# A change to a kernel

A Trainium2 kernel in raw Bass. Each change is traced through the code before it is run; then its result is given, and at the end why.

## The inputs

The reference program's inputs, by name, type and shape:

~~~text
x: float32 [64, 32, 512]
cond_128: float32 [64, 128]
fside_S_0: float32 [32]
L0_cond_W0: float32 [128, 128]
L0_cond_b0: float32 [128]
L0_cond_W1: float32 [128, 128]
L0_cond_b1: float32 [128]
L0_cond_W2: float32 [128, 8]
L0_cond_b2: float32 [8]
L0_cond_weight: float32 [8, 32, 32, 1]
L0_cond_bias_k: float32 [8, 32]
L0_attn_in_proj_w: float32 [10304, 512]
L0_attn_conv_weight: float32 [6144, 4]
L0_attn_conv_bias: float32 [6144]
L0_attn_dt_bias: float32 [64]
L0_attn_A_log: float32 [64]
L0_attn_D: float32 [64]
L0_attn_norm_weight: float32 [4096]
L0_attn_out_proj_w: float32 [512, 4096]
L0_cond2_weight: float32 [32, 8, 9]
L0_cond2_c_weight: float32 [32, 128]
L0_ffn_weight: float32 [512, 512]
L0_ffn_bias: float32 [512]
L0_ffn_centroids: float32 [64, 512]
L0_ffn_assignments: int32 [512]
~~~

## The kernel

This version passes the check below. Parts that the changes do not touch are left out, as marked.

~~~python
from contextlib import ExitStack
import concourse.bass as bass
from concourse import mybir
from concourse.alu_op_type import AluOpType as ALU
F32 = mybir.dt.float32
FR = mybir.dt.float32r
I32 = mybir.dt.int32
ACT = mybir.ActivationFunctionType
AX = mybir.AxisListType
NT = 16
NS = 32
XP = 520
RW = 3
RO = 2
C_ID, C_U, C_GM, C_WM, C_ONE, C_R, C_V, C_B4, C_T16, C_IOTA, C_END = 0, 128, 256, 384, 512, 640, 768, 800, 804, 820, 821
P_CW, P_CB, P_D, P_NW, P_B0, P_B1, P_DTB, P_AL, P_FS, P_END = 0, 192, 240, 272, 304, 305, 306, 307, 308, 309
ATANH = (0.3333333366025886, 0.19999853166420317, 0.14296178984803795, 0.10853288028800023, 0.11612164156967222)
GELU_IN = 128 + 128 + 64 + 8
class Queue:
    def __init__(self, book, step=1):
        self.items, self.book = [], book
    def wait(self, kind, key):
        self.items.append(("wait", kind, key))
    def op(self, fn, kind=None, key=None, step=1):
        if kind is not None:
            events = self.book.setdefault(kind, {})
            assert key not in events, (kind, key)
            events[key] = (len(events) + 1) * step
        self.items.append(("op", fn, kind, step))
    def emit(self, eng, sems):
        seen = {}
        for it in self.items:
            if it[0] == "wait":
                v = self.book[it[1]][it[2]]
                if seen.get(it[1], 0) < v:
                    eng.wait_ge(sems[it[1]], v)
                    seen[it[1]] = v
            else:
                ins = it[1](eng)
                if it[2] is not None:
                    ins.then_inc(sems[it[2]], it[3])
def adaln_attn_ffn_kernel(nc, x, emb, gin, b2, wbank, biask, w_in, w_dt, w_out, prm, cst, cw4, ctxw,
                          w_ffn, b_ffn, asg, x2s, out):
    ctx = ExitStack()
    with ctx:
        def sb(name, shape, dt=F32):
            return ctx.enter_context(nc.sbuf_tensor(name, shape, dt))
        acc = sb("acc", [128, NT, XP])
# ... lines 49 to 52 left out
        oh = sb("oh", [128, 4, 512], FR)
        ol = sb("ol", [128, 4, 512], FR)
        yh = sb("yh", [128, 2, 512], FR)
        yl = sb("yl", [128, 2, 512], FR)
# ... lines 57 to 89 left out
        C = sb("C", [128, C_END])
        P = sb("P", [128, P_END])
        AW = sb("AW", [128, NT, 32])
# ... lines 93 to 102 left out
        PS = ctx.enter_context(nc.psum_tensor("PS", [128, 8, 512], F32))
        PP, PT, PG, PY, PO = (0, 1, 4), 2, 3, (5, 6), (7, 7, 5, 6)
        SEG = (7, 6)
        book = {}
        pe, act, dve, pool, sp = (Queue(book) for _ in range(5))
# ... lines 108 to 111 left out
        def bc(a, *shape):
            return a.to_broadcast(list(shape))
# ... lines 114 to 121 left out
        for T in range(4):
# ... lines 123 to 132 left out
        def load_w(u, m):
            q = 10 * u + m
            if q >= RW:
                qq = q - RW
                sp.wait("w_lo", (qq // 10, qq % 10))
                sp.wait("w_hi", (qq // 10, qq % 10))
            sp.op(lambda e: e.dma_start(rw[:, q % RW, :], w_in[(10 * (u % 8) + m)]), f"ld_w{q % RW}", (u, m), 16)
        def load_o(u, j):
            q = 4 * u + j
            if q >= RO:
                qq = q - RO
                sp.wait("o_lo", (qq // 4, qq % 4))
                sp.wait("o_hi", (qq // 4, qq % 4))
            sp.op(lambda e: e.dma_start(ro[:, q % RO, :], w_out[4 * (u % 8) + j]), f"ld_o{q % RO}", (u, j), 16)
        def split_w_hi(u, m):
            q = 10 * u + m
            act.wait(f"ld_w{q % RW}", (u, m))
            if u >= 1:
                act.wait("proj", (2 * u - 1, m))
            act.op(lambda e: e.copy(wh[:, m, :], rw[:, q % RW, :]), "w_hi", (u, m))
        def split_w_lo(u, m):
            q = 10 * u + m
            pool.wait("w_hi", (u, m))
            pool.op(lambda e: e.tensor_tensor(wl[:, m, :], rw[:, q % RW, :], f(wh[:, m, :]), ALU.subtract), "w_lo", (u, m))
        def split_o_hi(u, j):
            q, c = 4 * u + j, P_NW + 4 * (u % 8) + j
            act.wait(f"ld_o{q % RO}", (u, j))
            if u >= 1:
                act.wait("O", (2 * u - 1, 3))
            act.op(lambda e: e.mul(oh[:, j, :], ro[:, q % RO, :], P[:, c:c + 1]), "o_hi", (u, j))
        def split_o_lo(u, j):
            q, c = 4 * u + j, P_NW + 4 * (u % 8) + j
            dve.wait("o_hi", (u, j))
            dve.op(lambda e: e.scalar_tensor_tensor(out=ol[:, j, :], in0=ro[:, q % RO, :], scalar=P[:, c:c + 1],
                                                    in1=f(oh[:, j, :]), op0=ALU.mult, op1=ALU.subtract), "o_lo", (u, j))
# ... lines 168 to 171 left out
        def keep_busy(times):
            pe.wait("ones", 0)
            for _ in range(times):
                pe.op(lambda e: e.matmul(PS[:, SEG[0], :], yh[:, 0, 0:128], yh[:, 0, :], start=True, stop=True))
# ... lines 176 to 201 left out
        dve.op(lambda e: e.tensor_tensor(lg, PS[0:64, PT, 0:8], b2t, ALU.add), "sx", 0)
        dve.wait("sx", 0)
        dve.op(lambda e: e.tensor_reduce(nm1, lg, AX.X, ALU.max, negate=True), "sx", 1)
        act.wait("sx", 1)
        act.op(lambda e: e.activation(eb, lg, ACT.Exp, bias=nm1, accum_out=sm1), "sxe", 0)
        dve.wait("sxe", 0)
        dve.op(lambda e: e.reciprocal(rc1, sm1), "sx", 2)
        dve.wait("sx", 2)
        dve.op(lambda e: e.tensor_scalar(att, eb, rc1, None, ALU.mult), "sx", 3)
        dve.wait("sx", 3)
        attx = cb[0:64, 1, 0:128].rearrange("p (t k) -> p t k", t=16)
        dve.op(lambda e: e.tensor_tensor(attx, bc(att.rearrange("p (o k) -> p o k", o=1), 64, 16, 8),
                                         bc(C[0:64, C_T16:C_T16 + 16].rearrange("p (t o) -> p t o", o=1), 64, 16, 8),
                                         ALU.mult), "sx", 4)
        keep_busy(6)
        pe.wait("sx", 4)
        pe.wait("ld_bk", 0)
        pe.op(lambda e: e.matmul(PS[:, PY[0], 0:128], C[0:64, C_R:C_R + 128], cb[0:64, 1, 0:128], start=True, stop=True), "mix", 0)
# ... lines 220 to 229 left out
        def mixing_weights_pool(c):
            pool.wait("mx", 0)
            pool.wait("ld_wb", 0)
            tmp = big[:, 1024 * c:1024 * c + 1024].rearrange("p (t o k) -> p t o k", t=4, o=32)
            pool.op(lambda e: e.tensor_tensor(
                tmp, bc(attr[:, 4 * c:4 * c + 4, :].rearrange("p t (o k) -> p t o k", o=1), 128, 4, 32, 8),
                bc(wb.rearrange("p (u o) k -> p u o k", u=1), 128, 4, 32, 8), ALU.mult), "mxp", (c, 8))
            for k in (4, 2, 1):
                dst = tmp[:, :, :, 0:k] if k > 1 else AW[:, 4 * c:4 * c + 4, :].rearrange("p t (o k) -> p t o k", k=1)
                pool.wait("mxp", (c, 2 * k))
                pool.op(lambda e, k=k, dst=dst: e.tensor_tensor(dst, tmp[:, :, :, 0:k], tmp[:, :, :, k:2 * k], ALU.add),
                        "mxp", (c, k))
        def mixing_weights_part(T, c):
            n = c - T
            attp = PS[:, PY[0], 0:128].rearrange("p (t k) -> p t k", t=16)
            tmp = big[:, 256 * T:256 * c].rearrange("p (t o k) -> p t o k", t=n, o=32)
            dve.op(lambda e: e.tensor_tensor(
                tmp, bc(attp[:, T:c, :].rearrange("p t (o k) -> p t o k", o=1), 128, n, 32, 8),
                bc(wb.rearrange("p (u o) k -> p u o k", u=1), 128, n, 32, 8), ALU.mult), "mxt", T)
            dve.wait("mxt", T)
            dve.op(lambda e: e.tensor_reduce(AW[:, T:c, :], tmp, AX.X, ALU.add), "awt", T)
        def bias_split():
            dve.wait("mix", 2)
            dve.op(lambda e: e.tensor_copy(agbh, PS[0:64, PG, 64:96]), "mx", 2)
            dve.wait("mx", 2)
            dve.op(lambda e: e.tensor_tensor(agbl, PS[0:64, PG, 64:96], f(agbh), ALU.subtract), "mx", 3)
# ... lines 256 to 271 left out
        def dt_weights():
            act.wait("ld_wd", 0)
            act.op(lambda e: e.copy(wdh[:, :], cb[:, 0, 0:256]), "wd", 0)
            dve.wait("wd", 0)
            dve.op(lambda e: e.tensor_tensor(wdl[:, :], cb[:, 0, 0:256], f(wdh[:, :]), ALU.subtract), "wdl", 0)
        def decay_rates():
            dve.wait("ld_p", 0)
            dve.op(lambda e: e.tensor_scalar(s4[:, 0:1], P[:, P_AL:P_AL + 1], 80.0, None, ALU.min), "al", 0)
            act.wait("al", 0)
            act.op(lambda e: e.activation(s4[:, 1:2], s4[:, 0:1], ACT.Exp), "rate", 0)
            dve.wait("rate", 0)
            dve.op(lambda e: e.tensor_scalar(scol[:, :], s4[:, 1:2], -1.0, None, ALU.mult), "al", 1)
        def X_bank(T):
            return (PT, PO[0], PY[1], PP[2], PY[0], PO[0], PY[1], PY[0])[T] if T < 8 else PT
# ... lines 286 to 315 left out
        def X_split(T, dst_h=None):
            a = 128 * (T % 8)
            src = PS[:, X_bank(T), :].rearrange("p (k t) -> p k t", k=4)
            act.wait("X", T)
            act.op(lambda e: e.copy(xh[:, :, a:a + 128], src), "xh", T)
            dve.wait("xh", T)
            dve.op(lambda e: e.tensor_tensor(xl[:, :, a:a + 128], src, f(xh[:, :, a:a + 128]), ALU.subtract), "xl", T)
        def D_bank(b):
            return PT if b == 0 else PY[0]
        def D_pe(b, free):
# ... lines 326 to 332 left out
            for k in range(4):
                for w, v in ((wdh, xh), (wdh, xl), (wdl, xh)):
                    fn = lambda e, k=k, w=w, v=v, n=n: e.matmul(PS[0:64, D_bank(b), :], w[:, 64 * k:64 * k + 64],
                                                                v[:, k, a:a + 512], start=(n == 0), stop=(n == 11))
                    pe.op(fn, "D", b) if n == 11 else pe.op(fn)
                    n += 1
        def D_chain(b):
            d, x = PS[:, D_bank(b), 0:256], PS[:, D_bank(b), 256:512]
            bias = P[0:64, P_DTB:P_DTB + 1]
            count = [0]
            def step(fn):
                if count[0]:
                    dve.wait("dch", (b, count[0] - 1))
                dve.op(fn, "dch", (b, count[0]))
                count[0] += 1
            def first():
# ... lines 349 to 360 left out
                dve.wait("de", b)
                step(lambda e: e.tensor_scalar(da[:, :], x, 2.0, None, ALU.add))
            def plus_max():
                dve.wait("dre", (b, 0))
                step(lambda e: e.scalar_tensor_tensor(out=dr[:, :], in0=dr[:, :], scalar=2.0, in1=d, op0=ALU.mult, op1=ALU.add))
            def last():
                dve.wait("al", 1)
                dve.wait("dch", (b, count[0] - 1))
                dve.op(lambda e: e.tensor_scalar(da[:, :], dr[:, :], scol[:, :], -120.0, ALU.mult, ALU.max), "dsp", b)
            fns = [lambda e: e.reciprocal(dr[:, :], da[:, :]),
                   lambda e: e.tensor_tensor(da[:, :], x, dr[:, :], ALU.mult),
                   lambda e: e.tensor_tensor(x, da[:, :], da[:, :], ALU.mult),
                   lambda e: e.tensor_scalar(dr[:, :], x, ATANH[4], None, ALU.mult)]
            fns += [lambda e, c=c: e.scalar_tensor_tensor(out=dr[:, :], in0=dr[:, :], scalar=c, in1=x, op0=ALU.add, op1=ALU.mult)
                    for c in ATANH[3:0:-1]]
            fns.append(lambda e: e.scalar_tensor_tensor(out=x, in0=dr[:, :], scalar=ATANH[0], in1=x, op0=ALU.add, op1=ALU.mult))
            fns.append(lambda e: e.scalar_tensor_tensor(out=dr[:, :], in0=x, scalar=1.0, in1=da[:, :], op0=ALU.add, op1=ALU.mult))
            return [first] + [lambda fn=fn: step(fn) for fn in fns] + [plus_max, last]
        def DT_pe(b, free):
            pe.wait("dsp", b)
            for w in free:
                pe.wait(*w)
            for i, src in enumerate((dr[:, 0:128], dr[:, 128:256], da[:, 0:128], da[:, 128:256])):
                fn = lambda e, i=i, src=src: e.transpose(PS[:, SEG[0], 128 * i:128 * i + 128], src, ident)
                pe.op(fn, "DT", b) if i == 3 else pe.op(fn)
        def DT_split(b):
            a = 4 * (b % 2)
            turned = lambda t: t[:, a:a + 4, :].rearrange("p (r i) c -> p i r c", r=2)
            dt, av_ = (PS[:, SEG[0], k:k + 256].rearrange("p (i r c) -> p i r c", i=2, r=2) for k in (0, 256))
            act.wait("DT", b)
            act.op(lambda e: e.copy(turned(dtt), dt), "dtt", b)
            act.op(lambda e: e.copy(turned(ah), av_), "ah", b)
            dve.wait("ah", b)
            dve.op(lambda e: e.tensor_tensor(turned(al), av_, f(turned(ah)), ALU.subtract), "alo", b)
        shared = [("mx", 3)]
        def who(n):
            return n // 16, (n % 16) // 2, n % 2
        def proj(n, m):
            half, g, tb = who(n)
# ... lines 400 to 403 left out
            if q >= 3:
# ... lines 405 to 407 left out
                else:
                    pe.wait("ev", (pn, pm_))
            elif q == 2:
                pe.wait("xl", 3)
            bank = PP[q % 3]
            i = 0
            for k in range(4):
                for w, v in ((wh, xh), (wh, xl), (wl, xh)):
                    fn = lambda e, k=k, w=w, v=v, i=i: e.matmul(PS[:, bank, :], w[:, m, 128 * k:128 * k + 128],
                                                                v[:, k, a:a + 512], start=(i == 0), stop=(i == 11))
                    pe.op(fn, "proj", (n, m)) if i == 11 else pe.op(fn)
                    i += 1
        def evac(n, m):
            half, g, tb = who(n)
            q = 10 * n + m
            bank = PP[q % 3]
            act.wait("proj", (n, m))
            if m < 6:
# ... lines 426 to 433 left out
                if z == 1 or z == 0:
                    act.wait("wdl", 0)
                act.op(lambda e: e.activation(cb[:, z % 2, :], PS[:, bank, :], ACT.Identity, bias=P[:, P_CB + c:P_CB + c + 1],
                                              scale=P[:, P_CW + 4 * c + 3:P_CW + 4 * c + 4]), "ev", (n, m))
            else:
                act.wait(*(("yg", (n - 1, 3)) if n >= 1 else ("mxp", (3, 1))))
                act.op(lambda e: e.activation(gate[:, m - 6, :], PS[:, bank, :], ACT.Silu), "ev", (n, m))
        def taps(n, m):
            half, g, tb = who(n)
            z, c = 6 * n + m, 6 * g + m
            cv = cb[:, z % 2, :].rearrange("p (s t) -> p s t", t=32)
            pv = PS[:, PP[(10 * n + m) % 3], :].rearrange("p (s t) -> p s t", t=32)
            dve.wait("ev", (n, m))
            for i, d in enumerate((1, 2, 3)):
                w = P[:, P_CW + 4 * c + 3 - d:P_CW + 4 * c + 4 - d]
                dve.op(lambda e, d=d, w=w: e.scalar_tensor_tensor(out=cv[:, :, d:32], in0=pv[:, :, 0:32 - d], scalar=w,
                                                                  in1=cv[:, :, d:32], op0=ALU.mult, op1=ALU.add),
                       "tap", (n, m, i))
                if i < 2:
# ... lines 453 to 468 left out
        def xsd_op(n, j):
            half, g, tb = who(n)
            act.wait("silu", (n, 2 + j))
            act.wait(*(("y", (n - 1, 3)) if n >= 1 else ("mxp", (3, 1))))
            c = P_D + 4 * g + j
            act.op(lambda e: e.mul(xsd[:, j, :], xs[:, j, :], P[:, c:c + 1]), "xsd", (n, j))
        def av(n):
            half, g, tb = who(n)
            b = 2 * half + tb
            pool.wait("dtt", b)
            pool.wait("ah", b)
            pool.wait("alo", b)
            if n >= 1:
                pool.wait("O", (n - 1, 3))
            for src, dst, kind in ((ah, avh, "avh"), (al, avl, "avl")):
                pool.op(lambda e, src=src, dst=dst: e.tensor_tensor(
                    dst.rearrange("p (i h t) -> p i h t", i=4, h=8),
                    bc(f(src[:, 4 * tb:4 * tb + 4, 8 * g:8 * g + 8]).rearrange("p i (h o) -> p i h o", o=1), 128, 4, 8, 32),
                    bc(C[:, C_V:C_V + 32].rearrange("p (a b t) -> p a b t", a=1, b=1), 128, 4, 8, 32), ALU.mult), kind, n)
        def seg(n):
            pe.wait("avh", n)
# ... lines 490 to 493 left out
            for r in range(2):
                if n >= 1:
                    pe.wait("acc", (n - 1, 1 + 2 * r))
                else:
                    pe.wait("xl", 5 + r)
                pe.op(lambda e, r=r: e.matmul(PS[:, SEG[r], :], uf[:, :], avh[:, 512 * r:512 * r + 512], start=True, stop=False))
                pe.op(lambda e, r=r: e.matmul(PS[:, SEG[r], :], uf[:, :], avl[:, 512 * r:512 * r + 512], start=False, stop=True),
                      "seg", (n, r))
        def expo(n):
            for r in range(2):
                act.wait("seg", (n, r))
                if n >= 1:
                    act.wait("M", (n - 1, 3))
                act.op(lambda e, r=r: e.activation(Lt[:, 512 * r:512 * r + 512], PS[:, SEG[r], :], ACT.Exp), "L", (n, r))
        def A(n, i):
# ... lines 509 to 517 left out
            for j in range(4):
                fn = lambda e, j=j: e.transpose(PS[:, PT, 128 * j:128 * j + 128], xs[:, j, a:a + 128], ident)
                pe.op(fn, "T", (n, i)) if j == 3 else pe.op(fn)
            pe.wait(*shared[0])
            shared[0] = ("Gm", (n, i))
            pe.op(lambda e: e.matmul(PS[:, PG, 128 * (i % 2):128 * (i % 2) + 128], Bs[:, a:a + 128], Cs[:, a:a + 128],
                                     start=True, stop=True), "G", (n, i))
        def A_dve(n, i):
            half, g, tb = who(n)
# ... lines 527 to 531 left out
            dve.op(lambda e: e.tensor_tensor(
                dtx[:, r, :].rearrange("p (h c) -> p h c", h=8), PS[:, PT, :].rearrange("p (h c) -> p h c", h=8),
                bc(dtt[:, 4 * tb + i, 8 * g:8 * g + 8].rearrange("p (h o) -> p h o", o=1), 128, 8, 64), ALU.mult), "dtx", (n, i))
            dve.wait("G", (n, i))
            if z >= 2:
                dve.wait("M", divmod(z - 2, 4))
            dve.op(lambda e: e.tensor_tensor(gmt[:, r, :], PS[:, PG, 128 * r:128 * r + 128], C[:, C_GM:C_GM + 128], ALU.mult),
                   "Gm", (n, i))
        def M_dve(n, i):
            r = i % 2
            if i >= 2 or n >= 1:
                dve.wait("Y", divmod(4 * n + i - 2, 4))
            dve.wait("L", (n, i // 2))
            dve.wait("Gm", (n, i))
            dve.op(lambda e: e.tensor_tensor(
                Mb[:, r], bc(Lt[:, 256 * i:256 * i + 256].rearrange("p (h o t) -> p h o t", h=8, o=1), 128, 8, 4, 32),
                bc(gmt[:, r, :].rearrange("p (o q t) -> p o q t", o=1, q=4), 128, 8, 4, 32), ALU.mult), "M", (n, i))
        def Y(n, i):
            z, r = 4 * n + i, i % 2
            pe.wait("M", (n, i))
            pe.wait("dtx", (n, i))
            if i >= 2:
                pe.wait("y", (n, i - 2))
            elif i == 1:
                pe.wait("L", (n, 1))
            elif n >= 1:
                pe.wait("acc", (n - 1, 2))
            if i == 0 and n in block_at:
                pe.wait("dsp", block_at[n])
            for h in range(8):
                c = 64 * (h % 2)
                fn = lambda e, h=h, c=c: e.matmul(PS[c:c + 64, PY[r], 128 * (h // 2):128 * (h // 2) + 128],
                                                  dtx[:, r, 64 * h:64 * h + 64], Mb[:, r, h], start=True, stop=True)
                pe.op(fn, "Y", (n, i)) if h == 7 else pe.op(fn)
        def y_dve(n, i):
            z, r, a = 4 * n + i, i % 2, 128 * i
# ... lines 568 to 577 left out
            dve.op(lambda e: e.tensor_tensor(y[:, r, :].rearrange("p (j t) -> p j t", j=4),
                                             PS[:, PY[r], :].rearrange("p (j t) -> p j t", j=4),
                                             xsd[:, :, a:a + 128], ALU.add), "y", (n, i))
            dve.wait("y", (n, i))
            for m in range(6, 10):
                dve.wait("ev", (n, m))
            if z >= 1:
                dve.wait("yl", divmod(z - 1, 4))
            dve.op(lambda e: e.tensor_tensor(yg[:, :].rearrange("p (j t) -> p j t", j=4),
                                             y[:, r, :].rearrange("p (j t) -> p j t", j=4),
                                             gate[:, :, a:a + 128], ALU.mult), "yg", (n, i))
        def y_act(n, i):
            z, r = 4 * n + i, i % 2
# ... lines 591 to 598 left out
            if z >= 2:
                act.wait("O", divmod(z - 2, 4))
            act.op(lambda e: e.copy(yh[:, r, :], yg[:, :]), "yh", (n, i))
        def y_pool(n, i):
            z, r = 4 * n + i, i % 2
            pool.wait("yq", (n, i))
            if z >= 1:
                pool.wait("ys2", divmod(z - 1, 4))
            pool.op(lambda e: e.tensor_tensor(ysum[:, :], yq[:, 0:256], yq[:, 256:512], ALU.add), "ys1", (n, i))
            pool.wait("ys1", (n, i))
            if z >= 2:
                pool.wait("S", divmod(z - 2, 4))
            pool.op(lambda e: e.tensor_tensor(yss[:, r, :], ysum[:, 0:128], ysum[:, 128:256], ALU.add), "ys2", (n, i))
            pool.wait("yh", (n, i))
            pool.op(lambda e: e.tensor_tensor(yl[:, r, :], yg[:, :], f(yh[:, r, :]), ALU.subtract), "yl", (n, i))
        def S(n, i):
            z, r = 4 * n + i, i % 2
            pe.wait("ys2", (n, i))
            pe.wait(*shared[0])
            shared[0] = ("var", (n, i))
            pe.op(lambda e: e.matmul(PS[:, PG, 256 + 128 * r:384 + 128 * r], yss[:, r, :], C[:, C_ONE:C_ONE + 128],
                                     start=True, stop=True), "S", (n, i))
        def rstd_dve(n, i):
            z, r = 4 * n + i, i % 2
            dve.wait("S", (n, i))
            if z >= 4:
                dve.wait("rs", divmod(z - 4, 4))
            dve.op(lambda e: e.tensor_scalar(vr[:, i:i + 1], PS[:, PG, 256 + 128 * r:257 + 128 * r], 1.0 / 512.0, 1e-5,
                                             ALU.mult, ALU.add), "var", (n, i))
        def rstd_pool(n, i):
            z = 4 * n + i
            pool.wait("var", (n, i))
            pool.wait("mh", 0)
            if z >= 4:
                pool.wait("acc", divmod(z - 4, 4))
            pool.op(lambda e: e.tensor_tensor(rs[:, i:i + 1], vr[:, i:i + 1], mh[:, 0:1], ALU.pow), "rs", (n, i))
        def O(n, i):
            z, r, u = 4 * n + i, i % 2, n // 2
            pe.wait("yh", (n, i))
            pe.wait("yl", (n, i))
            pe.wait("o_lo", (u, 3))
            if i == 0:
                pe.wait("L", (n, 0))
            elif i == 1:
                pe.wait("acc", (n, 0))
            else:
                pe.wait("y", (n, i))
            if i == 0 and n in block_at:
                pe.wait("ah", block_at[n])
                pe.wait("alo", block_at[n])
            q = 0
            for j in range(4):
                for v, w in ((yh, oh), (yh, ol), (yl, oh)):
                    fn = lambda e, j=j, v=v, w=w, q=q: e.matmul(PS[:, PO[i], :], v[:, r, 128 * j:128 * j + 128], w[:, j, :],
                                                                start=(q == 0), stop=(q == 11))
                    pe.op(fn, "O", (n, i)) if q == 11 else pe.op(fn)
                    q += 1
        def add_out(n, i):
            half, g, tb = who(n)
            T, r = 8 * half + 4 * tb + i, i % 2
            dve.wait("O", (n, i))
            dve.wait("rs", (n, i))
            dve.wait("X", T)
            if n >= 2 and g >= 1:
                dve.wait("acc", (n - 2, i))
            dve.op(lambda e: e.scalar_tensor_tensor(out=acc[:, T, 4:516], in0=PS[:, PO[i], :], scalar=rs[:, i:i + 1],
                                                    in1=acc[:, T, 4:516], op0=ALU.mult, op1=ALU.add), "acc", (n, i))
        dve.wait("ld_wb", 0)
        dve.wait("mx", 0)
# ... lines 668 to 672 left out
        for T in range(4):
            if T < 3:
                X_dve(T + 1)
            X_pe(T, [("mx", 1)] if T else [("sx", 0)])
            X_split(T)
            split_w_hi(0, T)
# ... lines 679 to 686 left out
        def X_tile(T, n):
            free = [{4: ("cxm", 0), 5: ("xl", 1), 6: ("xl", 2), 7: ("xl", 4)}.get(T, ("xl", T - 1))]
            if n >= 1:
                free.append(("dtx", (n - 1, 3)))
            X_pe(T, free)
            X_split(T)
        def stage(n):
# ... lines 694 to 696 left out
            for m in range(10 if real else 7):
                lag = 1
                if b is not None and 0 <= m - lag <= 3:
                    X_dve(4 * b + m - lag)
                if prev:
                    when = dict(O=(1, 3, 4, 5), rstd=(2, 4, 5, 6), acc=(2, 4, 5, 6)) if real else dict(O=(1, 2, 3, 4), rstd=(2, 3, 4, 5),
                                                                                                   acc=(2, 3, 4, 5))
                    at = lambda kind: [i for i in range(4) if when[kind][i] == m]
                    for i in at("rstd"):
                        rstd_dve(n - 1, i)
# ... lines 707 to 711 left out
                    if m <= 1:
                        A_dve(n - 1, m + 2)
                        M_dve(n - 1, m + 2)
                    for i in at("acc"):
                        add_out(n - 1, i)
                if real:
# ... lines 718 to 732 left out
                if real:
                    proj(n, m)
                    if n == 0 and m == 0:
                        D_pe(0, [("xl", 0)])
                    evac(n, m)
                    if n == 0 and m < 6:
                        split_w_hi(0, m + 4)
                        split_w_lo(0, m + 4)
# ... lines 741 to 747 left out
                    if m in (7, 8):
                        xsd_op(n, m - 5)
                    if n % 2 == 0 and 5 <= m <= 8:
                        split_o_hi(n // 2, m - 5)
                    if n % 2 == 0 and m >= 6:
                        split_o_lo(n // 2, m - 6)
                    if n % 2 == 1 and n < NS - 1:
                        split_w_hi(n // 2 + 1, m)
                        split_w_lo(n // 2 + 1, m)
                if n == 0 and m in (2, 3):
                    mixing_weights_pool(m)
                if n == 0 and m == 5:
                    DT_pe(0, [("xl", 5)])
                    DT_split(0)
                if b is not None:
                    if 1 <= m - lag <= 4:
                        X_tile(4 * b + m - 1 - lag, n)
                    if m == 6:
                        D_pe(b, [("acc", (n - 1, 2))] if n >= 1 else [("xl", 7)])
                        chain.extend(D_chain(b))
                if prev:
# ... lines 769 to 774 left out
                if real:
# ... lines 776 to 778 left out
                    if m >= 7:
                        A(n, m - 7)
                    if m == 9:
                        Y(n, 0)
                        Y(n, 1)
                        if b is not None:
                            DT_pe(b, [("L", (n, 0))])
                            DT_split(b)
                if prev and m == 0:
                    A(n - 1, 3)
                if n == NS:
                    if m == 4:
                        one_hot()
                    if m <= 3:
                        weights2(m)
                    if m >= 2:
                        second(m - 2)
        end_n = NS - 1
        def last_acc(T):
            return ("acc", (16 * (T // 8) + 14 + (T // 4) % 2, T % 4))
        def store_x2(T):
            sp.wait(*last_acc(T))
            sp.wait("pad", 1)
            sp.op(lambda e: e.dma_start(x2s[T], acc[:, T, :]), f"sx{T // 4}", T, 16)
        def G_of(T):
            w = (wh, wl)[(T % 4) // 2][:, :, :].rearrange("p a b -> p (a b)").bitcast(F32)
            return w[:, 2068 * (T % 2):2068 * (T % 2) + 2068].rearrange("p (b c) -> p b c", b=4)
        def load_G(T):
            sp.wait(f"sx{T // 4}", 4 * (T // 4) + 3)
            if T < 4:
                sp.wait("proj", (end_n, 4 if T % 2 == 0 else 8))
            else:
                sp.wait("cv", T - 4)
            for j in range(4):
                src = bass.AP(x2s.tensor, T * 128 * XP + j, [[XP, 32], [32 * XP, 4], [1, 517]])
                sp.op(lambda e, j=j, src=src: e.dma_start(G_of(T)[32 * j:32 * j + 32], src), f"ld_G{T % 4}", (T, j), 16)
        xhf = xh[:, :, :].rearrange("p a b -> p (a b)")
        xlf = xl[:, :, :].rearrange("p a b -> p (a b)")
        fh = xhf[:, 0:2304].rearrange("p (k c) -> p k c", k=4)
        fl = xlf[:, 0:2304].rearrange("p (k c) -> p k c", k=4)
        rwf = rw[:, :, :].rearrange("p a b -> p (a b)")
        rof = ro[:, :, :].rearrange("p a b -> p (a b)")
        raws = (rwf[:, 0:576], rwf[:, 576:1152], rof[:, 0:576], rwf[:, 0:576])
        bB = pb[:, :]
        asi, asf, ohf = xs[0:64, 2, :].bitcast(I32), xs[0:64, 3, :], Lt[0:64, 0:512]
        def x3_slot(f32r, T):
            return f32r[:, 2304 + 512 * (T % 3):2816 + 512 * (T % 3)]
        for u in range(16):
            if u == 0:
                for m in range(early, 10):
                    load_w(0, m)
            for j in range(4):
                load_o(u, j)
            if u < 15:
                for m in range(10):
                    load_w(u + 1, m)
            if u == 8:
                for T in range(8):
                    store_x2(T)
        sp.wait("w_lo", (15, 9))
        for k in (0, 1):
            sp.op(lambda e, k=k: e.dma_start(raws[k], w_ffn[k]), f"ld_f{k}", 0, 16)
        sp.wait("o_lo", (15, 3))
        sp.op(lambda e: e.dma_start(raws[2], w_ffn[2]), "ld_f2", 0, 16)
        load_G(0)
        load_G(2)
        load_G(1)
        load_G(3)
        sp.wait("fl", 0)
        sp.op(lambda e: e.dma_start(raws[3], w_ffn[3]), "ld_f3", 0, 16)
        sp.wait("silu", (end_n, 5))
        sp.op(lambda e: e.dma_start(bB, b_ffn), "ld_bf", 0, 16)
        sp.wait("T", (end_n, 3))
        for j in range(4):
            sp.wait("xsd", (end_n, j))
        sp.op(lambda e: e.dma_start(asi, asg), "ld_as", 0, 16)
        for T in range(8, 12):
            store_x2(T)
        def weights2(k):
            act.wait(f"ld_f{k}", 0)
            act.wait("proj", (end_n, 9))
            act.op(lambda e: e.copy(fh[:, k, :], raws[k]), "fh", k)
            pool.wait("fh", k)
            pool.op(lambda e: e.tensor_tensor(fl[:, k, :], raws[k], f(fh[:, k, :]), ALU.subtract), "fl", k)
        def one_hot():
            dve.wait("ld_as", 0)
            dve.op(lambda e: e.tensor_copy(asf, asi), "oh0", 0)
            dve.wait("oh0", 0)
            dve.wait("M", (end_n, 3))
            dve.op(lambda e: e.tensor_scalar(ohf, asf, C[0:64, C_IOTA:C_IOTA + 1], None, ALU.is_equal), "oh1", 0)
            dve.op(lambda e: e.memset(pmx[:, :], 0.0), "pm", -1)
        spots = [big[:, 2048 + 512 * T:2560 + 512 * T] for T in range(14)] + [dtx[:, 0, :], dtx[:, 1, :]]
        qs = sb("qs", [128, NT])
        def conv2(T):
            bank = PP[T % 2]
            pe.wait(f"ld_G{T % 4}", (T, 3))
            if T >= 2:
                pe.wait("x3", T - 2)
            else:
                pe.wait("ev", (end_n, 8 + T))
            G = G_of(T)
            for q, off in enumerate((0, 4, 5)):
                for b in range(4):
                    fn = lambda e, q=q, b=b, off=off: e.matmul(PS[32 * b:32 * b + 32, bank, :], w4[:, q, :],
                                                               G[:, b, off:off + 512], start=(q == 0), stop=(q == 2))
                    pe.op(fn, "cv", T) if (q == 2 and b == 3) else pe.op(fn)
        def x3_act(T):
            act.wait("cv", T)
            if T >= 2:
                act.wait("xt", T - 2)
            else:
                act.wait("T", (end_n, 3))
            act.op(lambda e: e.activation(xs[:, T % 2, :], PS[:, PP[T % 2], :], ACT.Identity, bias=cxb[:, T:T + 1]), "x3", T)
        def turn(T):
            pe.wait("x3", T)
            if T >= 1:
                pe.wait("x3l", T - 1)
            else:
                pe.wait("dtx", (end_n, 3))
            for k in range(4):
                fn = lambda e, k=k: e.transpose(PS[:, PT, 128 * k:128 * k + 128], xs[:, T % 2, 128 * k:128 * k + 128], ident)
                pe.op(fn, "xt", T) if k == 3 else pe.op(fn)
        def x3_split(T):
            act.wait("xt", T)
            if T >= 3:
                act.wait("ff", T - 3)
            act.op(lambda e: e.copy(x3_slot(xhf, T), PS[:, PT, :]), "x3h", T)
            dve.wait("x3h", T)
            dve.op(lambda e: e.tensor_tensor(x3_slot(xlf, T), PS[:, PT, :], f(x3_slot(xhf, T)), ALU.subtract), "x3l", T)
        FB = ((SEG[0], PP[2]), PY)
        def ffn(T):
            banks = FB[T % 2]
            pe.wait("x3l", T)
            pe.wait("fl", 3)
            if T >= 2:
                pe.wait("dn", (T - 2, 1))
            else:
                pe.wait("acc", (end_n, 1) if T == 0 else (end_n, 3))
            for c in range(2):
                q = 0
                for k in range(4):
                    for v, w in ((xhf, fh), (xhf, fl), (xlf, fh)):
                        fn = lambda e, k=k, v=v, w=w, q=q, c=c: e.matmul(
                            PS[:, banks[c], 0:288], x3_slot(v, T)[:, 128 * k:128 * k + 128],
                            w[:, k, 288 * c:288 * c + 288], start=(q == 0), stop=(q == 11))
                        pe.op(fn, "ff", T) if (q == 11 and c == 1) else pe.op(fn)
                        q += 1
        def ffn_ops(T):
            r = T % 2
            banks = FB[r]
            lgt = PS[:, banks[1], 224:288]
            nm, sx, rc = s4[:, 2 + r:3 + r], s4[:, 4 + r:5 + r], s4[:, 6 + r:7 + r]
            d = spots[T]
            dve.wait("ff", T)
            if T >= 1:
                dve.wait("fn", T - 1)
                dve.wait("q", T - 1)
            dve.op(lambda e: e.tensor_reduce(s4[:, 0:1], lgt, AX.X, ALU.max), "fm", T)
            dve.wait("fm", T)
            dve.op(lambda e: e.tensor_scalar(nm, s4[:, 0:1], -10.0, None, ALU.mult), "fn", T)
            act.wait("fn", T)
            if T >= 2:
                act.wait("pm", T - 2)
                act.wait("qm", T - 2)
            act.op(lambda e: e.activation(ex[:, r, :], lgt, ACT.Exp, bias=nm, scale=10.0, accum_out=sx), "se", T)
            dve.wait("ld_bf", 0)
            if T == 0:
                dve.wait("yh", (end_n, 3))
                dve.wait("Y", (end_n, 3))
            dve.op(lambda e: e.tensor_tensor(d[:, 0:288], PS[:, banks[0], 0:288], bB[:, 0:288], ALU.add), "dn", (T, 0))
            dve.wait("se", T)
            dve.op(lambda e: e.tensor_tensor(d[:, 288:512], PS[:, banks[1], 0:224], bB[:, 288:512], ALU.add), "dn", (T, 1))
            dve.op(lambda e: e.reciprocal(rc, sx), "frc", T)
            dve.wait("frc", T)
            dve.op(lambda e: e.tensor_scalar(ex[:, r, :], ex[:, r, :], rc, None, ALU.mult), "pp", T)
            dve.wait("pp", T)
            dve.wait("pm", T - 1)
            dve.op(lambda e: e.tensor_tensor(pmx[:, :], pmx[:, :], ex[:, r, :], ALU.max), "pm", T)
            dve.op(lambda e: e.tensor_reduce(s4[:, 1:2], ex[:, r, :], AX.X, ALU.max), "qm", T)
            dve.wait("qm", T)
            dve.op(lambda e: e.tensor_scalar(qs[:, T:T + 1], s4[:, 1:2], 0.01, None, ALU.is_gt), "q", T)
            dve.wait("q", T)
            dve.op(lambda e: e.scalar_tensor_tensor(out=d, in0=d, scalar=qs[:, T:T + 1], in1=acc[:, T, 4:516],
                                                    op0=ALU.mult, op1=ALU.add), "res", T)
        def second(step):
            if step < NT:
                conv2(step)
                x3_act(step)
            if 1 <= step <= NT:
                turn(step - 1)
                x3_split(step - 1)
            if 2 <= step <= NT + 1:
                ffn(step - 2)
                ffn_ops(step - 2)
            if step == 5:
                for T in range(12, 16):
                    store_x2(T)
            if step + 4 < NT:
                load_G(step + 4)
        for n in range(NS + 1):
            stage(n)
        for step in range(5, NT + 2):
            second(step)
        pe.wait("pm", NT - 1)
        pe.wait("x3l", NT - 1)
        pe.op(lambda e: e.transpose(PS[0:64, PT, 0:128], pmx[:, :], ident), "pt", 0)
        dve.wait("pt", 0)
        csel = gmt[0:64, 0, 0:128]
        dve.op(lambda e: e.tensor_reduce(sm[:, 40:41], PS[0:64, PT, 0:128], AX.X, ALU.max), "cs", 0)
        dve.wait("cs", 0)
        dve.op(lambda e: e.tensor_scalar(csel, bc(sm[:, 40:41], 64, 128), 0.01, None, ALU.is_gt), "cs", 1)
        pe.wait("cs", 1)
        pe.wait("oh1", 0)
        pe.wait("var", (end_n, 3))
        pe.op(lambda e: e.matmul(PS[:, PG, :], csel, ohf, start=True, stop=True), "rsel", 0)
        dve.wait("rsel", 0)
        for T in range(NT):
            dve.wait("res", T)
            dve.wait(f"sx{T // 4}", 4 * (T // 4) + 3)
            dve.op(lambda e, T=T: e.copy_predicated(acc[:, T, 4:516], PS[:, PG, :].bitcast(I32), spots[T]), "fin", T)
            sp.wait("fin", T)
            sp.op(lambda e, T=T: e.dma_start(out[T], acc[:, T, 4:516]), "st", T, 16)
        sp.wait("st", NT - 1)
        sems = {k: ctx.enter_context(nc.semaphore("s_" + k)) for k in book}
        block = ctx.enter_context(nc.Block())
        block.sync(lambda e: sp.emit(e, sems))
        block.tensor(lambda e: pe.emit(e, sems))
        block.scalar(lambda e: act.emit(e, sems))
        block.vector(lambda e: dve.emit(e, sems))
        block.gpsimd(lambda e: pool.emit(e, sems))
def kernel(x, cond_128, fside_S_0, L0_cond_W0, L0_cond_b0, L0_cond_W1, L0_cond_b1, L0_cond_W2, L0_cond_b2,
           L0_cond_weight, L0_cond_bias_k, L0_attn_in_proj_w, L0_attn_conv_weight, L0_attn_conv_bias, L0_attn_dt_bias,
           L0_attn_A_log, L0_attn_D, L0_attn_norm_weight, L0_attn_out_proj_w, L0_cond2_weight, L0_cond2_c_weight,
           L0_ffn_weight, L0_ffn_bias, L0_ffn_centroids, L0_ffn_assignments):
    import numpy as np
    import concourse.bacc as bacc
    from concourse.bass_utils import run_bass_kernel_spmd
    A = np.asarray
    cat = np.concatenate
    xa = A(x).reshape(16, 128, 512)
    embT = A(cond_128).T
    gin = cat([A(L0_cond_W0), A(L0_cond_W1), embT, A(L0_cond_W2)], axis=1)
    b2 = np.tile(A(L0_cond_b2)[None, :], (64, 1))
    wbank = np.tile(A(L0_cond_weight)[..., 0].transpose(2, 1, 0).reshape(32, 256), (4, 1))
    wi = A(L0_attn_in_proj_w)
    def lay(rows):
        return wi[rows].T.reshape(4, 128, 128).transpose(1, 0, 2).reshape(128, 512)
    rows = []
    for g in range(8):
        rows += [8192 + 128 * g, 9216 + 128 * g] + [4096 + 512 * g + 128 * j for j in range(4)] + [512 * g + 128 * j for j in range(4)]
    w_in = np.stack([lay(slice(r, r + 128)) for r in rows])
    w_dt = wi[10240:10304].T.reshape(4, 128, 64).transpose(1, 0, 2).reshape(128, 256)
    w_out = A(L0_attn_out_proj_w).T.reshape(32, 128, 512)
    cw, cb = A(L0_attn_conv_weight), A(L0_attn_conv_bias)
    cc = []
    for g in range(8):
        cc += [4096 + 128 * g, 5120 + 128 * g] + [512 * g + 128 * j for j in range(4)]
    cwp = np.stack([cw[c:c + 128] for c in cc], axis=1).reshape(128, 192)
    cbp = np.stack([cb[c:c + 128] for c in cc], axis=1)
    Dp = np.repeat(A(L0_attn_D), 64).reshape(32, 128).T
    nw = A(L0_attn_norm_weight).reshape(32, 128).T
    dtb = np.tile(A(L0_attn_dt_bias), 2)[:, None]
    alog = np.tile(A(L0_attn_A_log), 2)[:, None]
    prm = cat([cwp, cbp, Dp, nw, A(L0_cond_b0)[:, None], A(L0_cond_b1)[:, None], dtb, alog, np.tile(A(fside_S_0), 4)[:, None]], axis=1)
    p = np.arange(128)
    s = p % 32
    seq = p // 32
    same = seq[:, None] == seq[None, :]
# ... lines 1047 to 1060 left out
    wt = np.tile(w2.transpose(1, 2, 0), (4, 1, 1))
    cw4 = np.concatenate([np.stack([wt[:, j], wt[:, 4 + j], wt[:, 8]], axis=1) for j in range(4)]).reshape(128, 96)
    ctxw = np.tile(A(L0_cond2_c_weight).T, (1, 4))
    w_ffn = cat([A(L0_ffn_weight).T, A(L0_ffn_centroids).T], axis=1).reshape(4, 128, 576)
    b_ffn = np.tile(cat([A(L0_ffn_bias), np.zeros(64, np.float32)])[None, :], (128, 1))
    asg = np.tile(A(L0_ffn_assignments)[None, :], (64, 1))
    arrays = dict(x=xa, emb=embT, gin=gin, b2=b2, wbank=wbank, biask=A(L0_cond_bias_k), w_in=w_in, w_dt=w_dt, w_out=w_out,
                  prm=prm, cst=cst, cw4=cw4, ctxw=ctxw, w_ffn=w_ffn, b_ffn=b_ffn, asg=asg)
    nc = bacc.Bacc("TRN2", target_bir_lowering=False, num_devices=1, dynamic_dma_scratch_size=1024)
    maps, args = {}, []
    for name, a in arrays.items():
        a = np.ascontiguousarray(a)
        maps[f"in_{name}"] = a
        args.append(nc.dram_tensor(f"in_{name}", a.shape, mybir.dt.from_np(a.dtype), kind="ExternalInput").ap())
    o = nc.dram_tensor("out_x", (16, 128, 512), F32, kind="ExternalOutput").ap()
    x2s = nc.dram_tensor("x2s", (16, 128, XP), F32, kind="Internal").ap()
    adaln_attn_ffn_kernel(nc, *args, x2s, o)
    r = run_bass_kernel_spmd(nc, [maps], core_ids=[0])
    return r.results[0]["out_x"].reshape(64, 32, 512)
~~~

## The check

Each version is built for the chip and then run in the instruction-level simulator with its race detector on. The run must end, and the outputs must be finite and agree with the reference within bounds. A version can fail by a data race, a semaphore race, a deadlock, NaN or inf, wrong values, a read of memory that it has not written, or a refusal by the build. The simulator fills memory that was never written with NaN and refuses most reads of bytes that still belong to an earlier tile.

## Change 1, to the kernel above

~~~diff
--- before.py
+++ after.py
@@ -821,8 +821,13 @@
         raws = (rwf[:, 0:576], rwf[:, 576:1152], rof[:, 0:576], rwf[:, 0:576])
         bB = pb[:, :]
         asi, asf, ohf = xs[0:64, 2, :].bitcast(I32), xs[0:64, 3, :], Lt[0:64, 0:512]
-        def x3_slot(f32r, T):
-            return f32r[:, 2304 + 512 * (T % 3):2816 + 512 * (T % 3)]
+        LATE = 10
+        def x3_slot(high, T):
+            if T < LATE:
+                return (xhf if high else xlf)[:, 2304 + 512 * (T % 3):2816 + 512 * (T % 3)]
+            if T < LATE + 4:
+                return (oh if high else ol)[:, T - LATE, :]
+            return (yh if high else yl)[:, T - LATE - 4, :]
         for u in range(16):
             if u == 0:
                 for m in range(early, 10):
@@ -900,36 +905,46 @@
                 pe.op(fn, "xt", T) if k == 3 else pe.op(fn)
         def x3_split(T):
             act.wait("xt", T)
-            if T >= 3:
-                act.wait("ff", T - 3)
-            act.op(lambda e: e.copy(x3_slot(xhf, T), PS[:, PT, :]), "x3h", T)
+            if T >= LATE:
+                act.wait("O", (end_n, 3))
+            elif T >= 3:
+                act.wait("ff", (T - 3, 0))
+            act.op(lambda e: e.copy(x3_slot(True, T), PS[:, PT, :]), "x3h", T)
             dve.wait("x3h", T)
-            dve.op(lambda e: e.tensor_tensor(x3_slot(xlf, T), PS[:, PT, :], f(x3_slot(xhf, T)), ALU.subtract), "x3l", T)
+            dve.op(lambda e: e.tensor_tensor(x3_slot(False, T), PS[:, PT, :], f(x3_slot(True, T)), ALU.subtract), "x3l", T)
         FB = ((SEG[0], PP[2]), PY)
-        def ffn(T):
-            banks = FB[T % 2]
+        def ffn(T, c):
+            bank = FB[T % 2][c]
             pe.wait("x3l", T)
             pe.wait("fl", 3)
             if T >= 2:
-                pe.wait("dn", (T - 2, 1))
+                pe.wait("dn", (T - 2, c))
             else:
                 pe.wait("acc", (end_n, 1) if T == 0 else (end_n, 3))
-            for c in range(2):
-                q = 0
-                for k in range(4):
-                    for v, w in ((xhf, fh), (xhf, fl), (xlf, fh)):
-                        fn = lambda e, k=k, v=v, w=w, q=q, c=c: e.matmul(
-                            PS[:, banks[c], 0:288], x3_slot(v, T)[:, 128 * k:128 * k + 128],
-                            w[:, k, 288 * c:288 * c + 288], start=(q == 0), stop=(q == 11))
-                        pe.op(fn, "ff", T) if (q == 11 and c == 1) else pe.op(fn)
-                        q += 1
+            q = 0
+            for k in range(4):
+                for v, w in ((True, fh), (True, fl), (False, fh)):
+                    fn = lambda e, k=k, v=v, w=w, q=q: e.matmul(
+                        PS[:, bank, 0:288], x3_slot(v, T)[:, 128 * k:128 * k + 128],
+                        w[:, k, 288 * c:288 * c + 288], start=(q == 0), stop=(q == 11))
+                    pe.op(fn, "ff", (T, c)) if q == 11 else pe.op(fn)
+                    q += 1
+        def dense(T, c):
+            a, b = ((0, 288), (288, 512))[c]
+            dve.wait("ff", (T, c))
+            if T == 0:
+                dve.wait("yh", (end_n, 3))
+                dve.wait("Y", (end_n, 3))
+            if c == 1:
+                dve.wait("se", T)
+            dve.op(lambda e: e.tensor_tensor(spots[T][:, a:b], PS[:, FB[T % 2][c], 0:b - a], bB[:, a:b], ALU.add), "dn", (T, c))
         def ffn_ops(T):
             r = T % 2
             banks = FB[r]
             lgt = PS[:, banks[1], 224:288]
             nm, sx, rc = s4[:, 2 + r:3 + r], s4[:, 4 + r:5 + r], s4[:, 6 + r:7 + r]
             d = spots[T]
-            dve.wait("ff", T)
+            dve.wait("ff", (T, 1))
             if T >= 1:
                 dve.wait("fn", T - 1)
                 dve.wait("q", T - 1)
@@ -942,12 +957,9 @@
                 act.wait("qm", T - 2)
             act.op(lambda e: e.activation(ex[:, r, :], lgt, ACT.Exp, bias=nm, scale=10.0, accum_out=sx), "se", T)
             dve.wait("ld_bf", 0)
-            if T == 0:
-                dve.wait("yh", (end_n, 3))
-                dve.wait("Y", (end_n, 3))
-            dve.op(lambda e: e.tensor_tensor(d[:, 0:288], PS[:, banks[0], 0:288], bB[:, 0:288], ALU.add), "dn", (T, 0))
-            dve.wait("se", T)
-            dve.op(lambda e: e.tensor_tensor(d[:, 288:512], PS[:, banks[1], 0:224], bB[:, 288:512], ALU.add), "dn", (T, 1))
+            if T < LATE:
+                dense(T, 0)
+            dense(T, 1)
             dve.op(lambda e: e.reciprocal(rc, sx), "frc", T)
             dve.wait("frc", T)
             dve.op(lambda e: e.tensor_scalar(ex[:, r, :], ex[:, r, :], rc, None, ALU.mult), "pp", T)
@@ -958,6 +970,8 @@
             dve.wait("qm", T)
             dve.op(lambda e: e.tensor_scalar(qs[:, T:T + 1], s4[:, 1:2], 0.01, None, ALU.is_gt), "q", T)
             dve.wait("q", T)
+            if T >= LATE:
+                return
             dve.op(lambda e: e.scalar_tensor_tensor(out=d, in0=d, scalar=qs[:, T:T + 1], in1=acc[:, T, 4:516],
                                                     op0=ALU.mult, op1=ALU.add), "res", T)
         def second(step):
@@ -968,7 +982,9 @@
                 turn(step - 1)
                 x3_split(step - 1)
             if 2 <= step <= NT + 1:
-                ffn(step - 2)
+                ffn(step - 2, 1)
+                if step - 2 < LATE:
+                    ffn(step - 2, 0)
                 ffn_ops(step - 2)
             if step == 5:
                 for T in range(12, 16):
@@ -979,6 +995,8 @@
             stage(n)
         for step in range(5, NT + 2):
             second(step)
+        for T in range(LATE, LATE + 2):
+            ffn(T, 0)
         pe.wait("pm", NT - 1)
         pe.wait("x3l", NT - 1)
         pe.op(lambda e: e.transpose(PS[0:64, PT, 0:128], pmx[:, :], ident), "pt", 0)
@@ -987,17 +1005,38 @@
         dve.op(lambda e: e.tensor_reduce(sm[:, 40:41], PS[0:64, PT, 0:128], AX.X, ALU.max), "cs", 0)
         dve.wait("cs", 0)
         dve.op(lambda e: e.tensor_scalar(csel, bc(sm[:, 40:41], 64, 128), 0.01, None, ALU.is_gt), "cs", 1)
+        ffn(LATE + 2, 0)
         pe.wait("cs", 1)
         pe.wait("oh1", 0)
         pe.wait("var", (end_n, 3))
         pe.op(lambda e: e.matmul(PS[:, PG, :], csel, ohf, start=True, stop=True), "rsel", 0)
-        dve.wait("rsel", 0)
-        for T in range(NT):
+        for T in range(LATE + 3, NT):
+            ffn(T, 0)
+        rsel = PS[:, PG, :]
+        def stored(T, kind):
+            sp.wait(kind, T)
+            sp.op(lambda e: e.dma_start(out[T], acc[:, T, 4:516]), "st", T, 16)
+        def finish(T):
+            dve.wait("rsel", 0)
             dve.wait("res", T)
             dve.wait(f"sx{T // 4}", 4 * (T // 4) + 3)
-            dve.op(lambda e, T=T: e.copy_predicated(acc[:, T, 4:516], PS[:, PG, :].bitcast(I32), spots[T]), "fin", T)
-            sp.wait("fin", T)
-            sp.op(lambda e, T=T: e.dma_start(out[T], acc[:, T, 4:516]), "st", T, 16)
+            dve.op(lambda e: e.copy_predicated(acc[:, T, 4:516], rsel.bitcast(I32), spots[T]), "fin", T)
+            stored(T, "fin")
+        def finish_late(T):
+            d = spots[T]
+            dense(T, 0)
+            dve.wait("rsel", 0)
+            dve.wait("dn", (T, 0))
+            dve.op(lambda e: e.scalar_tensor_tensor(out=d, in0=d, scalar=qs[:, T:T + 1], in1=rsel, op0=ALU.mult, op1=ALU.mult), "sel", T)
+            pool.wait("sel", T)
+            pool.wait(f"sx{T // 4}", 4 * (T // 4) + 3)
+            pool.op(lambda e: e.tensor_tensor(acc[:, T, 4:516], acc[:, T, 4:516], d, ALU.add), "add", T)
+            stored(T, "add")
+        for T in range(4):
+            finish(T)
+        for T in range(LATE, NT):
+            finish_late(T)
+            finish(T - LATE + 4)
         sp.wait("st", NT - 1)
         sems = {k: ctx.enter_context(nc.semaphore("s_" + k)) for k in book}
         block = ctx.enter_context(nc.Block())
~~~

### Trace

1. Hunks, in the diff's order.
- `x3_slot(high, T)`, `LATE = 10`: T 0..9 keep the rotating slots of `xh`/`xl`; T 10..13 take `oh`/`ol` rows 0..3; T 14, 15 take `yh`/`yl` rows 0, 1.
- `x3_split`: T >= 10 waits `("O", (end_n, 3))`; T 3..9 waits `ff (T-3, 0)`.
- `ffn(T, c)`: one bank per call, `ff` keyed (T, c), wait `dn (T-2, c)`.
- `dense(T, c)`: the bias add, `dn (T, c)`, out of `ffn_ops`.
- `ffn_ops`: waits `ff (T, 1)`; for T >= 10 only `dense(T, 1)`, and no `res`.
- `second`: `ffn(.., 1)`, then `ffn(.., 0)` only below LATE.
- After the steps: `ffn(10, 0)`, `ffn(11, 0)`; `ffn(12, 0)` before the `rsel` matmul; `ffn(13..15, 0)` after it.
- Tail: `finish` for T 0..9, `finish_late` for T 10..15 with new semaphores `sel`, `add`, a Pool add into `acc`, and `stored`.

2. New slots. `oh` and `ol` are [128, 4, 512] FR, so rows 0..3 hold 512 columns each; `yh`, `yl` are [128, 2, 512], rows 0..1. T - 10 covers 0..3 and T - 14 covers 0..1. Are the old readers finished? `oh`, `ol`, `yh`, `yl` are read by the O matmuls, and the ACT copy waits `act.wait("O", (end_n, 3))`. The Trainium skill's tensor engine page states that matmuls complete in program order, so that event covers the earlier O groups. Pool's read of `yh` for `yl` is covered because O waits `pe.wait("yl", (n, i))`. The DVE write of the low part waits `x3h T`, which follows the ACT copy. This closes on the O wait.

3. Rotating slots T 3..9. T = 3 waits `ff (0, 0)`, T = 9 waits `ff (6, 0)`. In `second`, c = 1 is issued before c = 0, so `ff (T, 0)` is the later event and covers both halves' reads. Event values on `ff` are (0,1)=1, (0,0)=2, ..., (9,0)=20, then (10,1)=21 up to (15,1)=26, then the late c = 0 calls from 27. PE issues them in exactly this order. T 10..15 overwrite nothing of one another, and slots stay intact for the late c = 0 reads.

4. Banks. `FB = ((SEG[0], PP[2]), PY)` is ((7, 4), (5, 6)). Can `ffn(2, 1)` write bank 4 while ACT still reads the logits of T = 0? It waits `dn (0, 1)`, and `dense(0, 1)` waits `se 0`. The DVE max on the same logits is finished before `fn`, which waits `fm`, and `se` waits `fn`. `ffn(10, 0)` writes bank 7 after `dn (8, 0)`; `ffn(11, 0)` writes bank 5 after `dn (9, 0)`. For T = 0 and 1 the old acc waits stand for each call. No conflict here.

5. Moved waits. `dense` for T = 0 keeps `yh` and `Y (end_n, 3)` before either write to `spots[0]`; `ld_bf` is waited in `ffn_ops` before the first `dense`, and DVE is a strict queue. For T 10..15, `dense(T, 0)` comes much later on that queue, so `bB` is loaded. In-place `res` reads d after waits on `frc` and `q`, whose instructions follow `dn` on the in-order DVE queue.

6. Legality of new operands. `sel` has in0 in SBUF (`spots[T]`), in1 in PSUM (`rsel`), and a pointer scalar in `qs`: one PSUM tensor input. The Pool add reads and writes `acc` and d, all SBUF. Nothing here puts a PSUM operand on Pool.

7. Values of `dn`, by DVE program order. T 0..9 give two each: (0,0)=1, (0,1)=2, ..., (9,0)=19, (9,1)=20. T 10..15 in `ffn_ops` give only c = 1: (10,1)=21, ..., (15,1)=26. The next `dn` is created in `finish_late(10)` by `dense(T, 0)`: (10,0)=27, then (11,0)=28, and so on. No other call creates `dn (10, 0)`, since `if T < LATE: dense(T, 0)` skips it.

8. PE queue at the tail: `ffn(10, 0)` and `ffn(11, 0)` wait `dn` 17 and 19, both met. Then come `pm 15`, `x3l 15`, and the transpose `pt`. Next is `ffn(LATE + 2, 0)`, T = 12, whose lines give `pe.wait("dn", (T - 2, c))`, that is (10, 0), value 27. Only after these 12 matmuls come `pe.wait("cs", 1)` and the matmul that increments `rsel`.

9. DVE queue at the tail: wait `pt`, `cs 0`, `cs 1`. Then `for T in range(4): finish(T)`. `finish(0)` opens with `dve.wait("rsel", 0)`. `finish_late(10)`, which holds `dense(10, 0)`, is queued behind `finish(0)` to `finish(3)`.

10. Can either side get past? PE needs `dn` >= 27 and DVE has produced 26 by then. DVE needs `rsel` >= 1, and its only producer, `"rsel", 0`, lies on the PE queue behind the `dn` wait. Does `Queue.emit` drop the PE wait because a larger value was already seen? Earlier PE waits on `dn` reach at most (13, 1)=24 from `ffn(15, 1)`, so `seen` is 24 < 27 and `wait_ge` 27 is emitted. Does DVE drop its `rsel` wait? It is the first on that kind, value 1, so it is emitted. Is `finish_late` placed so that `dense` precedes the `rsel` wait? It does within that function, but `finish(0)` has already put the same wait ahead of it. The cycle is closed: PE waits for DVE's 27th `dn`, DVE waits for PE's `rsel`.

11. Could another engine break the cycle? ACT, Pool and SP increment neither `dn` nor `rsel`. The sequence is static and has no timing in it, so every schedule ends there.

12. Remaining tail places. The Pool add waits `sx{T // 4}` at its group's last store: T = 10 needs `sx2` (2, value of T = 11), T = 12..15 need `sx3`. It would read `acc` after the x2 stores. `ffn(13, 0)` waits `dn (11, 0)`, `ffn(14, 0)` waits `dn (12, 0)`; those would interleave with `finish_late` but are never reached. The left-out parts of `stage` and `seg` bear on none of these tail queues.

13. Weighing. The slots, bank reuse and operand rules hold as printed, and no earlier race was found. The PE wait on `dn (10, 0)` before `rsel`, against the DVE wait on `rsel` before `dn (10, 0)`, is certain on all schedules. The forecast is a hang at the tail, before any output tile is stored.

Verdict before the run: it deadlocks (chance of passing: 3 in 100).

### Result

The version deadlocked.

~~~text
DeadlockException: Deadlock detected!
simulate(): machine quiescent with 29 timeline(s) still parked — deadlock:
  core 0 I-11188: parked on SemWait { wait: SyncWait { sync_type: semaphore, id: 217, ant_name: Some("s_dn"), wait_mode: sem_ge_imm, wait_value: Some(27), wait_reg: None }, receive_overhead_ns: 29 }
  core 0 I-19028: parked on SemWait { wait: SyncWait { sync_type: semaphore, id: 226, ant_name: Some("s_rsel"), wait_mode: sem_ge_imm, wait_value: Some(1), wait_reg: None }, receive_overhead_ns: 11 }
  core 0 I-20937: parked on SemWait { wait: SyncWait { sync_type: semaphore, id: 229, ant_name: Some("s_sel"), wait_mode: sem_ge_imm, wait_value: Some(1), wait_reg: None }, receive_overhead_ns: 8 }
  core 0 I-20956: parked on SemWait { wait: SyncWait { sync_type: semaphore, id: 97, ant_name: Some("barrier_Pool_Activation_PE_DVE_SP_release"), wait_mode: sem_ge_imm, wait_value: Some(1), wait_reg: None }, receive_overhead_ns: 4 }
  core 0 I-861: 
~~~

## Trying a fix

Step 10 found it: PE is parked on `s_dn` 27, DVE on `s_rsel` 1. `ffn(12, 0)` must follow the `rsel` matmul. Separately, `st` ends with T = 9, so the wait on `NT - 1` counts 240 of 256 and must name tile 9. The message is cut.

~~~diff
--- before.py
+++ after.py
@@ -1006,10 +1006,9 @@
         dve.wait("cs", 0)
         dve.op(lambda e: e.tensor_scalar(csel, bc(sm[:, 40:41], 64, 128), 0.01, None, ALU.is_gt), "cs", 1)
-        ffn(LATE + 2, 0)
         pe.wait("cs", 1)
         pe.wait("oh1", 0)
         pe.wait("var", (end_n, 3))
         pe.op(lambda e: e.matmul(PS[:, PG, :], csel, ohf, start=True, stop=True), "rsel", 0)
-        for T in range(LATE + 3, NT):
+        for T in range(LATE + 2, NT):
             ffn(T, 0)
         rsel = PS[:, PG, :]
@@ -1038,5 +1037,5 @@
             finish_late(T)
             finish(T - LATE + 4)
-        sp.wait("st", NT - 1)
+        sp.wait("st", NT - LATE + 3)
         sems = {k: ctx.enter_context(nc.semaphore("s_" + k)) for k in book}
         block = ctx.enter_context(nc.Block())
~~~

PE now needs only `cs`, `oh1` and `var` for `rsel`; DVE then reaches `dense(10, 0)`, and each later `ffn(T, 0)` waits for a `dn` that follows. The order on `ff` stays 10 to 15. The last wait counts all sixteen stores. What remains is a fault in parts the hang hid: the Pool add, the new slots, or a dtype of `dtx` that is not printed. None is visible, so a pass is likely. Chance of passing: 88 in 100.

The patched version passed the check.

The patched version passed, which bears out the moved call; it was not run on a chip. The `st` hunk was not tested alone. "must follow the `rsel` matmul" is too strong: `dense(10, 0)` could instead stand ahead of DVE's `pt` wait. The patch cures the cycle with existing events, and gives up `ffn(12, 0)` as PE work while DVE computes `csel`. The deferral and the Pool adds stay.

## Why change 1 failed

The deciding rule comes from the code: each `Queue` is emitted in order, and two queues deadlock when each waits for an increment that the other issues only behind the wait at which it is itself held. Before the change every `dn` came from `ffn_ops`, ahead of DVE's first wait on `rsel`, so no bank release depended on the selection matmul. The semaphore cycle has no timing in it, so a chip would hang as well (not run); the Trainium skill's page on debugging hangs lists unsatisfiable semaphore waits as a cause.

The final wait has a rule of its own: it covers all stores only if its key names the store issued last. The old loop stored T 0 to 15 in order, which made `NT - 1` that key.

The trace in hindsight. The forecast was right, and by the true cause. Steps 7 to 10 decided it, and they hold. Step 12 passed over the last line, `sp.wait("st", NT - 1)`: stores now end 15, then 9, so the wait leaves the last store uncounted. The patched version waits on `NT - LATE + 3`, which is tile 9. What the checker would say to the short wait was not run.

To carry over. When work is deferred past a queue's final handshake, compute the semaphore value of each bank-release wait and check that its producer is not queued behind a wait on what this queue issues later; recheck too which event is last when a final wait names a fixed key.
